# A change to a kernel

A Trainium2 kernel in raw Bass. Each change is traced through the code before it is run; then its result is given, and at the end why.

## The inputs

From the reference program:

~~~python
kernel_name = 'mk_early_fusion_d1_tok_img768_r4_8f9491'
~~~

The reference program's inputs, by name, type and shape:

~~~text
x: float32 [32, 3, 224, 224]
txt: float32 [32, 128, 192]
L0_tok_ln_gamma: float32 [3840]
L0_tok_ln_beta: float32 [3840]
L0_tok_W: float32 [3840, 192]
L0_tok_b: float32 [192]
L0_attn_W_attn: float32 [192, 576]
L0_attn_b_attn: float32 [576]
L0_attn_W_proj: float32 [192, 192]
L0_attn_b_proj: float32 [192]
L0_ffn_switch_w: float32 [192, 8]
L0_ffn_switch_b: float32 [8]
L0_ffn_w1: float32 [8, 192, 768]
L0_ffn_b1: float32 [8, 768]
L0_ffn_w2: float32 [8, 768, 192]
L0_ffn_b2: float32 [8, 192]
~~~

## The kernel

This version passes the check below. Parts that the changes do not touch are left out, as marked.

~~~python
from contextlib import ExitStack
import concourse.bass as bass
from concourse import mybir
F32 = mybir.dt.float32
F32R = mybir.dt.float32r
BF16 = mybir.dt.bfloat16
F16 = mybir.dt.float16
I32 = mybir.dt.int32
ALU = mybir.AluOpType
ACT = mybir.ActivationFunctionType
AX_X = mybir.AxisListType.X
D = 192
HC = D // 2
HEADS, HD = 12, 16
HG = HEADS // 2
EXPERTS, FF = 8, 768
FCH = FF // 128
PIX, PCH = 121, 8
NPATCH, NTXT = 196, 128
T = NPATCH + NTXT
HT = T // 3
ROWS = [HT, HT, HT]
OFF = [0, HT, 2 * HT]
PATCHES = [HT, NPATCH - HT]
LEAD = HT - PATCHES[1]
PADDED = 2 * HT
WIN = 64
QB = 54
PLACE = 200
NBLK = T // QB
KW = QB + WIN - 1
PAD = WIN - 1
VTOK = 2 * QB
VD = HEADS * (HD + 1)
ORDER = [0, 3, 1, 4, 2, 5]
RG = HG // 2
PAIRS = NBLK // 2
GROUPS = 2 * RG
UNITS = PAIRS * RG
# ... lines 40 to 42 left out
VDX = VD + EXPERTS
DX = D + EXPERTS
# ... lines 45 to 49 left out
C_ID = 0
# ... lines 51 to 53 left out
C_EOFF = C_TOK + 3
# ... lines 55 to 61 stand in the diff
M_IX = M_MT + 3 * QB
MASKS = M_IX + KW
def cut(ap):
    return ap.bitcast(F32R)
# ... lines 66 to 68 left out
def build(nc, x, txt, wtok, gam, bet, btok, wattn, battn, wproj, bproj, wsw, bsw, w1, b1, w2, b2, const, numbers, out):
    NB = x.shape[0]
# ... lines 71 to 77 left out
    CW = C_KI + NTP
    with ExitStack() as ctx:
        def sb(name, shape, dt=F32):
            return ctx.enter_context(nc.sbuf_tensor(name, shape, dt))
        def sem(name):
            return ctx.enter_context(nc.semaphore(name))
        cst = sb("cst", [128, CW])
        ident = cst[:, C_ID:C_ID + 128]
        ones = sb("ones", [128, 128])
        onesb = sb("onesb", [128, 128], BF16)
# ... lines 88 to 106 left out
        rec = sb("rec", [128, HEADS])
# ... lines 108 to 118 left out
        OHb = sb("OHb", [128, 3, EXPERTS], BF16)
        POS = sb("POS", [128, 3, EXPERTS])
        SLF = sb("SLF", [128, 3])
        SLI = sb("SLI", [128, 3], I32)
        BASE = sb("BASE", [128, EXPERTS])
# ... lines 124 to 157 left out
        def front(name, shape):
            return front_turn.enter_context(nc.sbuf_tensor(name, shape, F32))
# ... lines 160 to 163 left out
        XTH = front("XTH", [HC + 1, 2, T])
        XTL = front("XTL", [HC, 2, T])
        WAH = front("WAH", [HC + 1, 2, 2 * D])
        WAL = front("WAL", [HC + 1, 2, 2 * D])
# ... lines 168 to 172 left out
        def batch(name, shape, dt=F32):
            return batch_turn.enter_context(nc.sbuf_tensor(name, shape, dt))
# ... lines 175 to 182 left out
        utrib = batch("utrib", [128, 128], BF16)
        mqb = batch("mqb", [2 * QB, 4, KW], BF16)
        MM = batch("MM", [KW + 1, NBLK, 2 * HG, QB], BF16)
# ... lines 186 to 199 left out
        ssq = batch("ssq", [PIX, PADDED])
        H = batch("H", [128, 3, D])
# ... lines 202 to 217 stand in the diff
        PME = batch("PME", [128, EXPERTS, TILES])
# ... lines 219 to 226 left out
        QD = arena[0:HC, 0:4 * T].rearrange("p (s g t) -> p s g t", s=2, g=2)
# ... lines 228 to 245 left out
        ST = banks("ST", [128, RG, 512])
        G = banks("G", [128, 4, 512])
        Y = banks("Y", [128, 512])
# ... lines 249 to 258 left out
        s_exp = sem("s_exp")
# ... lines 260 to 269 stand in the diff
        p_set = sem("p_set")
        p_tok = sem("p_tok")
        p_xt = sem("p_xt")
        p_qkv = sem("p_qkv")
        p_st = sem("p_st")
# ... lines 275 to 277 left out
        p_smax = sem("p_smax")
        p_sw = sem("p_sw")
        p_mt = sem("p_mt")
# ... lines 281 to 286 left out
        a_sq = sem("a_sq")
# ... lines 288 to 293 stand in the diff
        a_yt = sem("a_yt")
# ... lines 295 to 303 left out
        d_xt = sem("d_xt")
# ... lines 305 to 309 left out
        d_norm = sem("d_norm")
        d_h2 = sem("d_h2")
# ... lines 312 to 314 left out
        d_max = sem("d_max")
# ... lines 316 to 322 stand in the diff
        d_tab = sem("d_tab")
# ... lines 324 to 332 left out
        c_back = sem("c_back")
        c_sq = sem("c_sq")
        c_route = sem("c_route")
        c_srch = sem("c_srch")
        c_moe = sem("c_moe")
        g_set = sem("g_set")
        g_we = sem("g_we")
        g_te = sem("g_te")
        g_il = sem("g_il")
# ... lines 342 to 355 left out
                 for c in range(2) for e in range(0, EXPERTS, 2)]
# ... lines 357 to 363 stand in the diff
        @block.sync
        def _(sp):
            def load_txt(i):
                words = txt[bass.ds(i, 1), :, :].rearrange("o t d -> t (o d)")
                sp.dma_start(H[PATCHES[1]:HT, 1, :], words[0:LEAD, :]).then_inc(s_txt, 16)
                sp.dma_start(H[0:HT, 2, :], words[LEAD:NTXT, :]).then_inc(s_txt, 16)
            def load_img(i):
                sp.dma_start(img[:, :, :], x[bass.ds(i, 1), :, :, :].rearrange("o p k n -> p (o k) n")).then_inc(
                    s_img, 16)
# ... lines 373 to 386 left out
            sp.dma_start(WVV[HC:HC + 1, 1, :, 0:HD],
                         battn[2 * D:3 * D].rearrange("(o h d) -> o h d", o=1, d=HD)).then_inc(s_set, 16)
            sp.dma_start(WP[0:HC, :, 0:D], wproj.rearrange("(c k) n -> k c n", c=2)).then_inc(s_set, 16)
            sp.dma_start(WP[HC:HC + 1, 1, 0:D], bproj.rearrange("(o d) -> o d", o=1)).then_inc(s_set, 16)
            sp.dma_start(SBB[:, :], bsw.partition_broadcast(128)).then_inc(s_set, 16)
# ... lines 392 to 412 stand in the diff
                for par, rows, before in ((0, QB, PAD), (1, VTOK, KW - VTOK)):
# ... lines 414 to 431 stand in the diff
            sp.wait_ge(s_pd, 16)
# ... lines 433 to 460 left out
        @block.gpsimd
# ... lines 462 to 468 stand in the diff
            gp.wait_ge(s_cst, 16 * 5)
            for s, place in ((3, WTM2), (4, WTM3)):
                gp.wait_ge(s_ws[s], 16)
                nc.gpsimd.tensor_tensor(place[:, :, :], WS[:, s, :, :], GM[:, s, :].unsqueeze(2).broadcast_to(
                    [PIX, PCH, D]), ALU.mult).then_inc(g_we, 1)
# ... lines 474 to 482 stand in the diff
                    [KW + 1, 2 * HG, QB])).then_inc(g_set, 1)
            gp.wait_ge(g_set, SETS)
# ... lines 485 to 497 left out
            def second(a):
                gp.wait_ge(d_mv2, a + 1)
                nc.gpsimd.tensor_tensor(ve2[:, :], ROW[:, :, DX + 1], epsc[:, :], ALU.add).then_inc(g_e2, 1)
                gp.wait_ge(g_e2, a + 1)
                nc.gpsimd.tensor_tensor(ROW[:, :, DX + 1], ve2[:, :], neghalf[:, :], ALU.pow).then_inc(g_r2, 1)
            def scatter(a):
                gp.wait_ge(d_row, a + 1)
                hold()
                for j in range(3):
                    gp.indirect_dma_start(XS[:, :], bass.IndirectOffsetOnAxis(ap=SLI[0:ROWS[j], j:j + 1], axis=0),
                                          ROW[0:ROWS[j], j, :], None, bounds_check=DUMMY - 1,
                                          oob_is_err=False).then_inc(s_scat, 16)
            def image_low(i):
                gp.wait_ge(a_ih, i + 1)
                if not (isinstance(i, int) and i == 0):
# ... lines 513 to 535 stand in the diff
            def factors(k, u):
                pm, base = RT[:, u, DX + 2:DX + 3], k * KEEP
                gp.wait_ge(d_cmp, k + 1)
                nc.gpsimd.tensor_tensor(at[:, u, :], at[:, u, :], among[:, u, :], ALU.mult).then_inc(g_keep, 1)
# ... lines 540 to 569 left out
        def _(act):
            copy = nc.scalar.copy
            def square(i):
                act.wait_ge(s_img, 16 * (i + 1))
                if not (isinstance(i, int) and i == 0):
                    act.wait_ge(d_sq, i)
                nc.scalar.activation(sq[:, :, :], img[:, :, :], ACT.Square).then_inc(a_sq, 1)
# ... lines 577 to 582 stand in the diff
                if j == 2:
                    act.wait_ge(p_pv, 3 * a + 1)
                elif j == 0 and not (isinstance(a, int) and a == 0):
                    act.wait_ge(p_pv, 3 * a)
                nc.scalar.activation(PR[:, j % 2, :, :, :, :, :].rearrange("p m o g s q -> p m (o g s q)"),
                                     ST[0:KW, :, 0:8 * QB], ACT.Exp).then_inc(a_exp, 1)
            def y_turned(a, j):
# ... lines 590 to 629 stand in the diff
                    act.wait_ge(d_h2, 3 * i)
                act.wait_ge(d_xn, i + 1)
                copy(R[:, :, 0:D], H[:, :, :]).then_inc(a_r, 1)
# ... lines 633 to 669 stand in the diff
            act.wait_ge(d_sw, 1)
            for high, weights in ((WAH, WA), (WVH, WV)):
                for c in range(2):
                    copy(cut(high[0:HC + c, c, :]), weights[0:HC + c, c, :]).then_inc(a_wh, 1)
            act.wait_ge(d_we, 1)
# ... lines 675 to 688 stand in the diff
            act.wait_ge(s_scat, 48 * NB)
# ... lines 690 to 724 left out
        def _(pe):
            mm = nc.tensor.matmul
            def halves(o, lhs, rhs):
                mm(o, lhs(0, HC), rhs(0, HC), start=True, stop=False)
                return mm(o, lhs(1, HC + 1), rhs(1, HC + 1), start=False, stop=True)
            def tokens(i, j, chunks):
# ... lines 731 to 787 stand in the diff
                    mm(ST[0:2 * QB, r, 0:4 * KW], identb[0:2 * QB, 0:2 * QB],
                       mqb[:, 2 * min(u, 1):2 * min(u, 1) + 2, :].unsqueeze(2).broadcast_to([2 * QB, 2, 2, KW]),
                       start=True, stop=True, skip_group_check=True)
                for m in range(4):
                    t, g = 2 * u + m // 2, m % 2
                    for r in range(RG):
                        last = mm(ST[0:2 * QB, r, KW * m:KW * m + KW],
                                  QDb[32 * r:32 * r + 32, g, t, :, :].rearrange("p s q -> p (s q)"),
                                  KTb[32 * r:32 * r + 32, g, QB * t:QB * t + KW],
# ... lines 797 to 818 stand in the diff
                            last = mm(ST[0:KW, r, place:place + 2 * QB], KT[32 * r:32 * r + 32, g, QB * t:QB * t + KW],
                                      QD[32 * r:32 * r + 32, :, g, QB * t:QB * t + QB],
                                      start=False, stop=True, skip_group_check=True)
                last.then_inc(p_st, 1)
            def weighted(a, j):
# ... lines 824 to 920 stand in the diff
            for c in range(2):
# ... lines 922 to 945 left out
            for c in range(2):
                for half in range(2):
                    last = mm(ST[0:HC + c, 1, EXPERTS * c:EXPERTS * (c + 1)], WPT[:, half, c, 0:HC + c],
# ... lines 949 to 960 stand in the diff
            steps = TAU_STEPS + IDX_STEPS
# ... lines 962 to 1031 left out
        def _(dve):
            class Chain:
                def __init__(self, s, base=0):
                    self.s, self.base, self.n = s, base, 0
                def __call__(self, ins):
                    self.n += 1
                    ins.then_inc(self.s, 1)
                    dve.wait_ge(self.s, self.base + self.n)
# ... lines 1040 to 1046 stand in the diff
            v.memset(BASE[:, :], 0.0)
# ... lines 1048 to 1107 left out
            last.then_inc(d_sw, 1)
# ... lines 1109 to 1115 stand in the diff
                v.scalar_tensor_tensor(tvar[:, :, :], patches[:, :, D + 2:D + 3], 1.0 / PATCH_DIM, msq[:, :, :],
                                       ALU.mult, ALU.subtract).then_inc(d_tvar, 1)
# ... lines 1118 to 1138 left out
            def normed(i):
                dve.wait_ge(d_mv, i + 1)
                dve.wait_ge(g_r1, i + 1)
                if not (isinstance(i, int) and i == 0):
                    dve.wait_ge(p_xt, 2 * i)
                for j in range(3):
                    last = v.tensor_scalar(XN[:, j, :], H[:, j, :], MV[:, j, 0:1], rstd1[:, j:j + 1],
                                           ALU.subtract, ALU.mult)
                last.then_inc(d_xn, 1)
            def squares(i):
# ... lines 1149 to 1153 left out
                s(v.tensor_tensor(sq[:, 0:2, :], sq[:, 0:2, :], sq[:, 2:4, :], ALU.add))
# ... lines 1155 to 1172 stand in the diff
                    dve.wait_ge(p_yt, 3 * a + 1)
                elif j == 0 and not (isinstance(a, int) and a == 0):
                    dve.wait_ge(p_yt, 3 * a)
                yv = Y[:, 0:HEADS * (HD + 1)].rearrange("p (h d) -> p h d", h=HEADS)
                link(v.reciprocal(rec[:, :], yv[:, :, HD]))
                v.tensor_tensor(ysb[:, j % 2, :].rearrange("p (h d) -> p h d", h=HEADS), yv[:, :, 0:HD],
                                rec[:, :].unsqueeze(2).broadcast_to([128, HEADS, HD]), ALU.mult).then_inc(d_norm, 1)
            def second(a, j):
                first = isinstance(a, int) and a == 0
                if j == 0:
                    if not first:
                        dve.wait_ge(s_scat, 48 * a)
# ... lines 1185 to 1191 stand in the diff
                for j in range(3):
# ... lines 1193 to 1226 left out
            def place(a, link):
                dve.wait_ge(a_el, a + 1)
                link(v.tensor_reduce(ES[:, :], EL[:, :, :], AX_X, ALU.add))
# ... lines 1230 to 1238 stand in the diff
                link(v.tensor_reduce(SLF[:, :], POS[:, :, :], AX_X, ALU.add))
# ... lines 1240 to 1243 left out
                v.tensor_scalar(TK[:, :], TK[:, :], float(T), None, ALU.add).then_inc(d_row, 1)
# ... lines 1245 to 1299 stand in the diff
            body(NB + 1, False, False, True, False)
# ... lines 1301 to 1434 left out
def _constants(np, nb, times):
# ... lines 1436 to 1455 left out
    c[:, C_EOFF:C_EOFF + EXPERTS] = e * (nb * T + 128)
# ... lines 1457 to 1462 stand in the diff
# ... lines 1463 to 1465 left out
def kernel(**inputs):
# ... lines 1467 to 1477 left out
    patches = padded[:, cc, yy, xx].reshape(nb, PIX, PCH, NPATCH)
# ... lines 1479 to 1496 left out
~~~

## The check

Each version is built for the chip and then run in the instruction-level simulator with its race detector on. The run must end, and the outputs must be finite and agree with the reference within bounds. A version can fail by a data race, a semaphore race, a deadlock, NaN or inf, wrong values, a read of memory that it has not written, or a refusal by the build. The simulator fills memory that was never written with NaN and refuses most reads of bytes that still belong to an earlier tile.

## Change 1, to the kernel above

~~~diff
--- before.py
+++ after.py
@@ -55,7 +55,8 @@
 C_W8 = C_EOFF + EXPERTS
 C_EI = C_W8 + EXPERTS
 C_CNT = C_EI + EXPERTS
-C_KI = C_CNT + 1
+C_QM = C_CNT + 1
+C_KI = C_QM + 2
 M_UT = 0
 M_MQ = M_UT + 128
 M_MT = M_MQ + 3 * KW
@@ -202,16 +203,14 @@
         R = batch("R", [128, 3, DX])
         TMP = batch("TMP", [HT, 2, D])
         XN = batch("XN", [128, 3, D])
-        QS = batch("QS", [HC, 2, T])
-        QSb = batch("QSb", [HC, 2, T], BF16)
         KT = batch("KT", [HC, 2, PAD + T])
         KTb = batch("KTb", [HC, 2, PAD + T], BF16)
         QDb = batch("QDb", [HC, 2, NBLK, 2, QB], BF16)
         VT = batch("VT", [VTOK, 3, VDX])
         V = batch("V", [KW, NBLK, VD])
-        MX80 = batch("MX80", [2 * QB, 80])
-        M = MX80[:, 0:NBLK * GROUPS].rearrange("p (u t m g) -> p u t m g", u=PAIRS, t=2, m=RG)
-        mT = batch("mT", [NBLK * GROUPS, 2 * QB], BF16)
+        MX80 = batch("MX80", [2 * QB, PAIRS, 80])
+        M = MX80[:, :, 0:2 * GROUPS].rearrange("p u (t m g) -> p u t m g", t=2, m=RG)
+        mT = batch("mT", [2 * GROUPS, PAIRS, 2 * QB], BF16)
         ysb = batch("ysb", [128, 2, D])
         YT = batch("YT", [HC + 1, 2, T])
         ROW = batch("ROW", [128, 3, RW])
@@ -260,10 +259,8 @@
         s_w2 = sem("s_w2")
         s_img = sem("s_img")
         s_txt = sem("s_txt")
-        s_qd = sem("s_qd")
-        s_qdb = sem("s_qdb")
         s_v = sem("s_v")
-        s_mrow = sem("s_mrow")
+        s_mrow = [sem(f"s_mrow{u}") for u in range(PAIRS)]
         s_pd = sem("s_pd")
         s_px = sem("s_px")
         s_scat = sem("s_scat")
@@ -288,6 +285,7 @@
         a_wh = sem("a_wh")
         a_ih = sem("a_ih")
         a_xt = sem("a_xt")
+        a_qb = sem("a_qb")
         a_qk = sem("a_qk")
         a_v = sem("a_v")
         a_exp = sem("a_exp")
@@ -316,7 +314,7 @@
         d_ls = sem("d_ls")
         d_log = sem("d_log")
         d_oh = sem("d_oh")
-        d_mt = sem("d_mt")
+        d_mt = [sem(f"d_mt{u}") for u in range(PAIRS)]
         d_pref = sem("d_pref")
         d_row = sem("d_row")
         d_cn = sem("d_cn")
@@ -357,7 +355,7 @@
         parts += [(W2HL[:, e, :, 0, :], W2HL[:, e, :, 1, :], W2[:, e, :, 1, :]) for e in range(EXPERTS)]
         block = ctx.enter_context(nc.Block())
         SET_LOADS = 9
-        SETS = 8 + NBLK
+        SETS = 6 + NBLK
         SHIFTS = [3, 4, 0, 1, 2]
         EXP_LOADS = 5
         KEEP = 4
@@ -392,21 +390,14 @@
             sp.dma_start(B2[:, :, :], b2.partition_broadcast(128)).then_inc(s_set, 16)
             sp.wait_ge(d_set, 1)
             load_txt(0)
-            def front(i, more):
-                if more:
-                    sp.wait_ge(a_sq, i + 1)
-                    sp.wait_ge(a_ih, i + 1)
-                    sp.wait_ge(g_il, i + 1)
-                    load_img(i + 1)
-                sp.wait_ge(a_qk, 4 * i + 2)
-                for a in range(HG):
-                    sp.dma_start(QDb[HD * a:HD * a + HD, :, :, a % 2, :],
-                                 QSb[HD * a:HD * a + HD, :, :].rearrange("p g (t q) -> p g t q", q=QB)).then_inc(
-                                     s_qdb, 16)
-                if not (isinstance(i, int) and i == 0):
-                    sp.wait_ge(p_st, 3 * i)
-                for a in range(HG):
-                    sp.dma_start(QD[HD * a:HD * a + HD, a % 2, :, :], QS[HD * a:HD * a + HD, :, :]).then_inc(s_qd, 16)
+            def next_img(i):
+                sp.wait_ge(a_sq, i)
+                sp.wait_ge(a_ih, i)
+                sp.wait_ge(g_il, i)
+                load_img(i)
+            def body(i, more, more2):
+                if more2:
+                    next_img(i + 2)
                 if not (isinstance(i, int) and i == 0):
                     sp.wait_ge(p_pv, 3 * i)
                 sp.wait_ge(a_v, 2 * i + 2)
@@ -414,18 +405,22 @@
                     win = V[:, :, :].rearrange("p (s w) d -> p w s d", w=2)
                     sp.dma_start(win[before:KW, par, :, :], VT[0:rows, :, 0:VD]).then_inc(s_v, 16)
                     sp.dma_start(win[0:before, par, 1:3, :], VT[VTOK - before:VTOK, 0:2, 0:VD]).then_inc(s_v, 16)
-                sp.wait_ge(d_mt, i + 1)
-                sp.dma_start(MM[KW:KW + 1, :, :, :].rearrange("o t h q -> o (t h q)").rearrange(
-                    "o (m q) -> o m q", q=2 * QB), mT[:, :]).then_inc(s_mrow, 16)
+                def max_row(u):
+                    sp.wait_ge(d_mt[u], i + 1)
+                    sp.dma_start(MM[KW:KW + 1, 2 * u:2 * u + 2, :, :].rearrange("o t h q -> o (t h q)").rearrange(
+                        "o (m q) -> o m q", q=2 * QB), mT[:, u, :]).then_inc(s_mrow[u], 16)
+                max_row(0)
+                max_row(1)
                 if more:
                     sp.wait_ge(a_r, i + 1)
                     load_txt(i + 1)
-            front(0, NB > 1)
-            if NB > 2:
-                with sp.Fori(1, NB - 1) as i:
-                    front(i, True)
-            if NB > 1:
-                front(NB - 1, False)
+                max_row(2)
+            next_img(1)
+            body(0, True, True)
+            with sp.Fori(1, NB - 2) as i:
+                body(i, True, True)
+            body(NB - 2, True, False)
+            body(NB - 1, False, False)
             sp.wait_ge(d_row, NB)
             sp.dma_start(PD.rearrange("e p g -> p e g"), PME[:, :, :]).then_inc(s_pd, 16)
             sp.dma_start(TX, numbers).then_inc(s_px, 16)
@@ -462,7 +457,6 @@
         def _(gp):
             nc.gpsimd.memset(neghalf[:, :], -0.5).then_inc(g_set, 1)
             nc.gpsimd.memset(epsc[:, :], EPS).then_inc(g_set, 1)
-            nc.gpsimd.memset(QDb[:, :, :, :, :], 0.0).then_inc(g_set, 1)
             nc.gpsimd.memset(KT[:, :, :], 0.0).then_inc(g_set, 1)
             nc.gpsimd.memset(KTb[:, :, :], 0.0).then_inc(g_set, 1)
             nc.gpsimd.memset(V[:, :, :], 1.0).then_inc(g_set, 1)
@@ -474,9 +468,8 @@
             gp.wait_ge(g_we, 2)
             nc.gpsimd.tensor_tensor(WTM2[:, :, :], WTM2[:, :, :], WTM3[:, :, :], ALU.add).then_inc(g_we, 1)
             gp.wait_ge(g_we, 3)
-            nc.gpsimd.memset(QD[:, :, :, :], 0.0).then_inc(g_set, 1)
             nc.gpsimd.memset(YT[HC:HC + 1, :, :], 1.0).then_inc(g_set, 1)
-            gp.wait_ge(g_set, 8)
+            gp.wait_ge(g_set, 6)
             for t in range(NBLK):
                 at_mask = M_MT + QB * min(t, 2)
                 nc.gpsimd.tensor_copy(MM[:, t, :, :], masks[0:KW + 1, at_mask:at_mask + QB].unsqueeze(1).broadcast_to(
@@ -513,23 +506,26 @@
                     gp.wait_ge(p_tok, i)
                 nc.gpsimd.tensor_tensor(cut(imgL[:, :, 0:NPATCH]), img[:, :, :], imgH[:, :, 0:NPATCH],
                                         ALU.subtract).then_inc(g_il, 1)
+            def body(i, back, do_route, more, more2):
+                if do_route:
+                    scatter(i - 2)
+                if back:
+                    second(i - 1)
+                if more:
+                    front(i + 1)
+                if more2:
+                    image_low(i + 2)
             image_low(0)
             front(0)
             image_low(1)
-            front(1)
-            image_low(2)
-            second(0)
-            with gp.Fori(2, NB - 1) as i:
-                front(i)
-                image_low(i + 1)
-                scatter(i - 2)
-                second(i - 1)
-            front(NB - 1)
-            scatter(NB - 3)
-            second(NB - 2)
-            scatter(NB - 2)
-            second(NB - 1)
-            scatter(NB - 1)
+            body(0, False, False, True, True)
+            body(1, True, False, True, True)
+            with gp.Fori(2, NB - 2) as i:
+                body(i, True, True, True, True)
+            body(NB - 2, True, True, True, False)
+            body(NB - 1, True, True, False, False)
+            body(NB, True, True, False, False)
+            body(NB + 1, False, True, False, False)
             for n, (high, low, weights) in enumerate(parts):
                 gp.wait_ge(a_split, n + 1)
                 nc.gpsimd.tensor_tensor(cut(low), weights, high, ALU.subtract).then_inc(g_split, 1)
@@ -577,6 +573,7 @@
             def image_high(i):
                 if not (isinstance(i, int) and i == 0):
                     act.wait_ge(p_tok, i)
+                act.wait_ge(s_img, 16 * (i + 1))
                 copy(cut(imgH[:, :, 0:NPATCH]), img[:, :, :]).then_inc(a_ih, 1)
             def exps(a, j):
                 act.wait_ge(p_st, 3 * a + j + 1)
@@ -590,40 +587,46 @@
                 act.wait_ge(p_yt, 3 * a + j + 1)
                 if j == 0 and not (isinstance(a, int) and a == 0):
                     act.wait_ge(p_proj, 3 * a)
+                place = G[0:HC, 0, :] if j == 0 else ST[0:HC, j - 1, :]
                 for c in range(2):
-                    last = copy(YT[0:HC, c, :].rearrange("p (s j q) -> p s j q", s=2, j=3)[:, :, j, :],
-                                G[0:HC, 0, 128 * c:128 * c + 128].rearrange("p (s q) -> p s q", s=2)[:, :, 0:QB])
+                    last = copy(YT[0:HC, c, 2 * QB * j:2 * QB * j + 2 * QB].rearrange("p (s q) -> p s q", s=2),
+                                place[:, 128 * c:128 * c + 128].rearrange("p (s q) -> p s q", s=2)[:, :, 0:QB])
                 last.then_inc(a_yt, 1)
             def x_turned(i):
                 if not (isinstance(i, int) and i == 0):
                     act.wait_ge(p_qkv, 6 * i)
                 for c in range(2):
                     act.wait_ge(p_xt, 2 * i + c + 1)
-                    copy(cut(XTH[0:HC, c, :]), G[0:HC, 1 + c, 0:T]).then_inc(a_xt, 1)
+                    copy(cut(XTH[0:HC, c, :]), G[0:HC, 2 + c, 0:T]).then_inc(a_xt, 1)
             def queries_keys(i):
                 first = isinstance(i, int) and i == 0
                 if not first:
-                    act.wait_ge(s_qd, 16 * HG * i)
-                    act.wait_ge(s_qdb, 16 * HG * i)
-                for g in range(2):
-                    act.wait_ge(p_qkv, 6 * i + g + 1)
-                    bank = 3 * g
-                    act.mul(QS[:, g, :], G[0:HC, bank, 0:T], HD ** -0.5)
-                    act.mul(QSb[:, g, :], G[0:HC, bank, 0:T], HD ** -0.5).then_inc(a_qk, 1)
+                    act.wait_ge(p_smax, UNITS * i)
                 for g in range(2):
                     act.wait_ge(p_qkv, 6 * i + g + 3)
-                    if g == 0 and not first:
-                        act.wait_ge(p_st, 3 * i)
-                        act.wait_ge(p_smax, UNITS * i)
-                    copy(KT[0:HC, g, PAD:PAD + T], G[0:HC, 1 + g, 0:T])
-                    copy(KTb[:, g, PAD:PAD + T], G[0:HC, 1 + g, 0:T]).then_inc(a_qk, 1)
+                    for w in range(2):
+                        nc.scalar.activation(QDb[:, g, :, w, :], G[0:HC, 2 + g, 0:T].rearrange("p (t q) -> p t q", q=QB),
+                                       ACT.Identity, scale=cst[0:HC, C_QM + w:C_QM + w + 1])
+                for g in range(2):
+                    act.wait_ge(p_qkv, 6 * i + g + 5)
+                    last = copy(KTb[:, g, PAD:PAD + T], G[0:HC, g, 0:T])
+                last.then_inc(a_qb, 1)
+                if not first:
+                    act.wait_ge(p_st, 3 * i)
+                for g in (1, 0):
+                    copy(KT[0:HC, g, PAD:PAD + T], G[0:HC, g, 0:T]).then_inc(a_qk, 1)
+                for g in range(2):
+                    for w in range(2):
+                        last = nc.scalar.activation(QD[:, w, g, :], G[0:HC, 2 + g, 0:T], ACT.Identity,
+                                              scale=cst[0:HC, C_QM + w:C_QM + w + 1])
+                    last.then_inc(a_qk, 1)
             def values(i, n):
                 m0, m1 = ((0, 2), (2, 3))[n]
                 if n == 0 and not (isinstance(i, int) and i == 0):
                     act.wait_ge(s_v, 64 * i)
                     act.wait_ge(d_rx, i)
-                act.wait_ge(p_qkv, 6 * i + n + 5)
-                copy(VT[:, m0:m1, :], G[0:VTOK, (3, 1)[n], 0:(m1 - m0) * VDX].rearrange("p (m d) -> p m d", d=VDX)).then_inc(
+                act.wait_ge(p_qkv, 6 * i + n + 1)
+                copy(VT[:, m0:m1, :], G[0:VTOK, n, 0:(m1 - m0) * VDX].rearrange("p (m d) -> p m d", d=VDX)).then_inc(
                     a_v, 1)
             def residual(i, back):
                 if back:
@@ -633,37 +636,30 @@
             def router_exp(a):
                 act.wait_ge(d_ls, a + 1)
                 nc.scalar.activation(EL[:, :, :], LS[:, :, :], ACT.Exp).then_inc(a_el, 1)
-            def body(i, front, back, route, more):
+            def body(i, front, back, route, more, more2):
                 b, c = i - 1, i - 2
-                if back:
-                    exps(b, 0)
-                if more and back:
-                    square(i + 1)
-                if back:
-                    exps(b, 1)
-                if more and back:
-                    image_high(i + 1)
-                if back:
-                    exps(b, 2)
-                    y_turned(b, 0)
                 if front:
                     x_turned(i)
-                    queries_keys(i)
-                if more and not back:
+                if more:
                     square(i + 1)
-                    image_high(i + 1)
+                if front:
+                    values(i, 0)
+                    values(i, 1)
                 if back:
                     y_turned(b, 1)
+                    y_turned(b, 2)
                 if route:
                     router_exp(c)
                 if front:
-                    values(i, 0)
-                if back:
-                    y_turned(b, 2)
+                    queries_keys(i)
+                    residual(i, back)
+                    exps(i, 0)
+                if more2:
+                    image_high(i + 2)
                 if front:
-                    values(i, 1)
-                    residual(i, back)
-            act.wait_ge(s_img, 16)
+                    exps(i, 1)
+                    exps(i, 2)
+                    y_turned(i, 0)
             image_high(0)
             act.wait_ge(d_set, 1)
             act.wait_ge(s_set, 16 * SET_LOADS)
@@ -675,14 +671,15 @@
             copy(cut(WEH[:, :, :]), WE[:, :, :]).then_inc(a_wh, 1)
             act.wait_ge(g_set, SETS)
             square(0)
-            body(0, True, False, False, True)
-            body(1, True, True, False, True)
-            body(2, True, True, True, True)
-            with act.Fori(3, NB - 1) as i:
-                body(i, True, True, True, True)
-            body(NB - 1, True, True, True, False)
-            body(NB, False, True, True, False)
-            body(NB + 1, False, False, True, False)
+            image_high(1)
+            body(0, True, False, False, True, True)
+            body(1, True, True, False, True, True)
+            with act.Fori(2, NB - 2) as i:
+                body(i, True, True, True, True, True)
+            body(NB - 2, True, True, True, True, False)
+            body(NB - 1, True, True, True, False, False)
+            body(NB, False, True, True, False, False)
+            body(NB + 1, False, False, True, False, False)
             act.wait_ge(s_exp, 16 * EXP_LOADS)
             act.wait_ge(s_set, 16 * SET_LOADS)
             act.wait_ge(d_row, NB)
@@ -731,57 +728,61 @@
                 if j == 0 and chunks[0] == 0:
                     pe.wait_ge(g_il, i + 1)
                     if not (isinstance(i, int) and i == 0):
-                        pe.wait_ge(a_v, 2 * i - 1)
+                        pe.wait_ge(a_qk, 4 * i - 3)
                 for k in chunks:
                     for a, w in ((imgH, WEH), (imgH, WEL), (imgL, WEH)):
-                        mm(G[0:HT, 3, PLACE * j:PLACE * j + D + 2], cut(a[:, k, HT * j:HT * j + HT]), cut(w[:, k, :]),
+                        mm(G[0:HT, 1, PLACE * j:PLACE * j + D + 2], cut(a[:, k, HT * j:HT * j + HT]), cut(w[:, k, :]),
                            start=(k == 0 and a is imgH and w is WEH), stop=(k == PCH - 1 and a is imgL))
             def patch_squares(i):
                 pe.wait_ge(d_sq, i + 1)
                 for j in range(2):
-                    last = mm(G[0:HT, 3, PLACE * j + D + 2:PLACE * j + D + 3], ssq[:, HT * j:HT * j + HT],
+                    last = mm(G[0:HT, 1, PLACE * j + D + 2:PLACE * j + D + 3], ssq[:, HT * j:HT * j + HT],
                               cst[0:PIX, C_CNT:C_CNT + 1], start=True, stop=True)
                 last.then_inc(p_tok, 1)
             def x_turn(i, back):
                 pe.wait_ge(d_tok, i + 1)
                 pe.wait_ge(d_xn, i + 1)
                 if not (isinstance(i, int) and i == 0):
-                    pe.wait_ge(a_v, 2 * i)
+                    pe.wait_ge(a_qk, 4 * i)
+                    if not (isinstance(i, int) and i == 1):
+                        pe.wait_ge(d_h2, 3 * (i - 1))
                 for c in range(2):
                     for j in range(3):
-                        last = nc.tensor.transpose(G[0:HC, 1 + c, OFF[j]:OFF[j] + ROWS[j]],
+                        last = nc.tensor.transpose(G[0:HC, 2 + c, OFF[j]:OFF[j] + ROWS[j]],
                                                    XN[0:ROWS[j], j, c * HC:(c + 1) * HC],
                                                    ident[0:ROWS[j], 0:ROWS[j]])
                     last.then_inc(p_xt, 1)
             SPLIT = [(XTH, 0, c, HC + c) for c in range(2)] + [(XTH, 1, c, HC + c) for c in range(2)] + [
                 (XTL, 0, c, HC) for c in range(2)]
-            def project_qk(i, back):
-                pe.wait_ge(a_xt, 2 * i + 2)
-                for n in range(4):
-                    bank = (0, 3, 1, 2)[n]
-                    if n == 0 and back:
+            def project_qk(i, n):
+                bank = (2, 3, 0, 1)[n]
+                if n == 0:
+                    pe.wait_ge(d_xt, 2 * i + 2)
+                if n >= 2:
+                    pe.wait_ge(a_v, 2 * i + n - 1)
+                for m, (xs, part, c, r) in enumerate(SPLIT):
+                    last = mm(G[0:HC, bank, 0:T], cut((WAH, WAL)[part][0:r, c, HC * n:HC * n + HC]),
+                              cut(xs[0:r, c, :]), start=(m == 0), stop=(m == len(SPLIT) - 1))
+                last.then_inc(p_qkv, 1)
+            def project_v(i, m, back):
+                if m == 0:
+                    pe.wait_ge(a_xt, 2 * i + 2)
+                    if back:
                         pe.wait_ge(a_yt, 3 * (i - 1) + 1)
-                    for m, (xs, part, c, r) in enumerate(SPLIT):
-                        if n == 0 and xs is XTL:
-                            pe.wait_ge(d_xt, 2 * i + c + 1)
-                        last = mm(G[0:HC, bank, 0:T], cut((WAH, WAL)[part][0:r, c, HC * n:HC * n + HC]),
-                                  cut(xs[0:r, c, :]), start=(m == 0), stop=(m == len(SPLIT) - 1))
-                    last.then_inc(p_qkv, 1)
-            def project_v(i, m):
-                n = m // 2
-                pe.wait_ge(a_qk, 4 * i + 2 + n)
                 for k, (xs, part, c, r) in enumerate(SPLIT):
-                    last = mm(G[0:VTOK, (3, 1)[n], VDX * (m % 2):VDX * (m % 2) + VDX],
+                    if m == 0 and xs is XTL:
+                        pe.wait_ge(d_xt, 2 * i + c + 1)
+                    last = mm(G[0:VTOK, m // 2, VDX * (m % 2):VDX * (m % 2) + VDX],
                               cut(xs[0:r, c, VTOK * m:VTOK * (m + 1)]), cut((WVH, WVL)[part][0:r, c, :]),
                               start=(k == 0), stop=(k == len(SPLIT) - 1))
                 if m > 0:
                     last.then_inc(p_qkv, 1)
             def maxima(i, u, back):
                 if u == 0:
-                    pe.wait_ge(s_qdb, 16 * HG * (i + 1))
-                    pe.wait_ge(a_qk, 4 * i + 4)
+                    pe.wait_ge(a_qb, i + 1)
                     if back:
                         pe.wait_ge(a_exp, 3 * i)
+                        pe.wait_ge(a_yt, 3 * i)
                 for r in range(RG):
                     if u > 0:
                         pe.wait_ge(d_max, UNITS * i + RG * (u - 1) + r + 1)
@@ -797,22 +798,28 @@
                                   start=False, stop=True, skip_group_check=True)
                         if m == 3:
                             last.then_inc(p_smax, 1)
-            def max_turn(i):
-                pe.wait_ge(d_max, UNITS * i + UNITS)
-                nc.tensor.transpose(ST[0:80, 1, 0:2 * QB], MX80[:, :], ident[0:2 * QB, 0:2 * QB]).then_inc(p_mt, 1)
+            def max_turn(i, u, route):
+                pe.wait_ge(d_max, UNITS * i + RG * (u + 1))
+                if u > 0:
+                    pe.wait_ge(d_mt[u - 1], i + 1)
+                elif route:
+                    pe.wait_ge(d_pref, i - 1)
+                elif not (isinstance(i, int) and i == 0):
+                    pe.wait_ge(d_norm, 3 * i)
+                nc.tensor.transpose(Y[0:80, 0:2 * QB], MX80[:, u, :], ident[0:2 * QB, 0:2 * QB]).then_inc(p_mt, 1)
             def scores(a, j):
                 if j == 0:
-                    pe.wait_ge(s_qd, 16 * HG * (a + 1))
-                    pe.wait_ge(s_mrow, 16 * (a + 1))
+                    pe.wait_ge(a_qk, 4 * a + 4)
                     pe.wait_ge(d_max, UNITS * a + UNITS)
                 else:
                     pe.wait_ge(a_exp, 3 * a + j)
+                pe.wait_ge(s_mrow[j], 16 * (a + 1))
                 for r in range(RG):
                     mm(ST[0:KW, r, 0:8 * QB], identx[:, :],
-                       MM[:, j:NBLK:PAIRS, 4 * r:4 * r + 4, :].rearrange("p t h q -> p t (h q)"),
+                       MM[:, 2 * j:2 * j + 2, 4 * r:4 * r + 4, :].rearrange("p t h q -> p t (h q)"),
                        start=True, stop=True, skip_group_check=True)
                 for s in range(2):
-                    t = j + PAIRS * s
+                    t = 2 * j + s
                     for g in range(2):
                         for r in range(RG):
                             place = 2 * QB * (2 * s + g)
@@ -824,97 +831,89 @@
                 pe.wait_ge(a_exp, 3 * a + j + 1)
                 if j == 0:
                     pe.wait_ge(s_v, 64 * (a + 1))
+                    pe.wait_ge(d_mt[2], a + 1)
                 if not (j == 0 and isinstance(a, int) and a == 0):
                     pe.wait_ge(d_norm, 3 * a + j)
                 for h in range(HEADS):
                     for s in range(2):
                         last = mm(Y[64 * s:64 * s + QB, (HD + 1) * h:(HD + 1) * (h + 1)],
                                   PR[:, j % 2, h % HG // 2, s, h // HG, h % 2, :],
-                                  V[:, j + PAIRS * s, (HD + 1) * h:(HD + 1) * (h + 1)],
+                                  V[:, 2 * j + s, (HD + 1) * h:(HD + 1) * (h + 1)],
                                   start=True, stop=True)
                 last.then_inc(p_pv, 1)
             def y_turn(a, j):
                 pe.wait_ge(d_norm, 3 * a + j + 1)
+                if j == 0 and not (isinstance(a, int) and a == 0):
+                    pe.wait_ge(d_h2, 3 * a - 2)
+                place = G[0:HC, 0, :] if j == 0 else ST[0:HC, j - 1, :]
                 for c in range(2):
-                    last = nc.tensor.transpose(G[0:HC, 0, 128 * c:128 * c + 118], ysb[0:118, j % 2, c * HC:(c + 1) * HC],
+                    last = nc.tensor.transpose(place[:, 128 * c:128 * c + 118], ysb[0:118, j % 2, c * HC:(c + 1) * HC],
                                                ident[0:118, 0:118])
                 last.then_inc(p_yt, 1)
-            def project_out(a, j, front, route):
-                if j == 0:
-                    pe.wait_ge(a_yt, 3 * a + 3)
-                    if route:
-                        pe.wait_ge(d_pref, a)
-                if j == 2 and front:
-                    pe.wait_ge(a_v, 2 * (a + 1) + 2)
-                halves(G[0:ROWS[j], (2, 0, 1)[j], 0:DX], lambda c, r: YT[0:r, c, OFF[j]:OFF[j] + ROWS[j]],
+            def project_out(a, j, front):
+                pe.wait_ge(a_yt, 3 * a + j + 1)
+                if front:
+                    pe.wait_ge(a_qk, 4 * (a + 1) + 2 + j)
+                halves(G[0:ROWS[j], (0, 2, 3)[j], 0:DX], lambda c, r: YT[0:r, c, OFF[j]:OFF[j] + ROWS[j]],
                        lambda c, r: WP[0:r, c, :]).then_inc(p_proj, 1)
-            def prefixes(a):
-                pe.wait_ge(d_h2, 3 * a + 3)
+            def prefixes(a, last_one):
+                if not last_one:
+                    pe.wait_ge(d_norm, 3 * a + 6)
                 pe.wait_ge(d_oh, a + 1)
                 for j in range(3):
                     for m in range(j):
-                        mm(G[:, 2, 8 * j:8 * j + 8], onesb[0:ROWS[m], :], OHb[0:ROWS[m], m, :],
+                        mm(Y[:, 8 * j:8 * j + 8], onesb[0:ROWS[m], :], OHb[0:ROWS[m], m, :],
                            start=(m == 0), stop=False)
-                    mm(G[:, 2, 8 * j:8 * j + 8], utrib[0:ROWS[j], :], OHb[0:ROWS[j], j, :], start=(j == 0), stop=True)
+                    mm(Y[:, 8 * j:8 * j + 8], utrib[0:ROWS[j], :], OHb[0:ROWS[j], j, :], start=(j == 0), stop=True)
                 for j in range(3):
-                    last = mm(G[:, 2, 24:32], onesb[0:ROWS[j], :], OHb[0:ROWS[j], j, :], start=(j == 0), stop=(j == 2))
+                    last = mm(Y[:, 24:32], onesb[0:ROWS[j], :], OHb[0:ROWS[j], j, :], start=(j == 0), stop=(j == 2))
                 last.then_inc(p_pref, 1)
-            def body(i, front, back, route):
+            def body(i, front, back, route, more):
                 b, c = i - 1, i - 2
-                if front:
-                    tokens(i, 0, range(0, 2))
-                if back:
-                    max_turn(b)
-                if front:
-                    tokens(i, 0, range(2, PCH))
-                    tokens(i, 1, range(0, 4))
-                if back:
-                    scores(b, 0)
-                if front:
-                    tokens(i, 1, range(4, PCH))
-                    patch_squares(i)
-                if back:
-                    scores(b, 1)
-                    weighted(b, 0)
-                    scores(b, 2)
-                    weighted(b, 1)
-                    if not (isinstance(b, int) and b == 0):
-                        pe.wait_ge(d_h2, 3 * b)
-                    y_turn(b, 0)
                 if front:
                     x_turn(i, back)
                 if back:
                     weighted(b, 2)
                 if front:
-                    project_qk(i, back)
+                    for m in range(3):
+                        project_v(i, m, back)
                 if back:
-                    if front:
-                        pe.wait_ge(a_qk, 4 * i + 1)
-                    else:
-                        pe.wait_ge(a_yt, 3 * b + 1)
                     y_turn(b, 1)
-                if front:
-                    project_v(i, 0)
-                if route:
-                    if front:
-                        pe.wait_ge(a_qk, 4 * i + 4)
-                    prefixes(c)
-                if front:
-                    maxima(i, 0, back)
-                    project_v(i, 1)
-                if back:
-                    pe.wait_ge(a_yt, 3 * b + 2)
                     y_turn(b, 2)
                 if front:
+                    project_qk(i, 0)
+                if route:
+                    prefixes(c, not back)
+                if front:
+                    for n in range(1, 4):
+                        project_qk(i, n)
+                    maxima(i, 0, back)
+                if more:
+                    tokens(i + 1, 0, range(0, 6))
+                if front:
+                    max_turn(i, 0, route)
                     maxima(i, 1, back)
-                    project_v(i, 2)
-                if back:
-                    project_out(b, 0, front, route)
+                if more:
+                    tokens(i + 1, 0, range(6, PCH))
+                    tokens(i + 1, 1, range(0, 3))
                 if front:
+                    max_turn(i, 1, route)
                     maxima(i, 2, back)
                 if back:
-                    project_out(b, 1, front, route)
-                    project_out(b, 2, front, route)
+                    for j in range(3):
+                        project_out(b, j, front)
+                if front:
+                    scores(i, 0)
+                    max_turn(i, 2, route)
+                if more:
+                    tokens(i + 1, 1, range(3, PCH))
+                    patch_squares(i + 1)
+                if front:
+                    scores(i, 1)
+                    weighted(i, 0)
+                    scores(i, 2)
+                    weighted(i, 1)
+                    y_turn(i, 0)
             pe.wait_ge(s_cst, 16 * 5)
             pe.wait_ge(d_set, 1)
             pe.wait_ge(s_sw, 16)
@@ -949,12 +948,16 @@
                               WV[0:HC, half, VD:VDX], start=(half == 0), stop=(half == 1))
             last.then_inc(p_sw, 1)
             pe.wait_ge(d_sw, 3)
-            body(0, True, False, False)
-            body(1, True, True, False)
-            with pe.Fori(2, NB) as i:
-                body(i, True, True, True)
-            body(NB, False, True, True)
-            body(NB + 1, False, False, True)
+            for j in range(2):
+                tokens(0, j, range(0, PCH))
+            patch_squares(0)
+            body(0, True, False, False, True)
+            body(1, True, True, False, True)
+            with pe.Fori(2, NB - 1) as i:
+                body(i, True, True, True, True)
+            body(NB - 1, True, True, True, False)
+            body(NB, False, True, True, False)
+            body(NB + 1, False, False, True, False)
             with pe.Fori(0, TAU_STEPS + IDX_STEPS) as n:
                 pe.wait_ge(d_cn, n + 1)
                 mm(TX2[:, 0, 0:1], blkh[:, :], CN[:, :], start=True, stop=True).then_inc(p_cnt, 1)
@@ -1040,7 +1043,7 @@
             v = nc.vector
             FRONT, BACK, ROUTE = 4, 4, 13
             v.memset(H[:, :, :], 0.0)
-            v.memset(MX80[:, :], 0.0)
+            v.memset(MX80[:, :, :], 0.0)
             v.memset(ones[:, :], 1.0)
             v.memset(ROW[:, :, :], 0.0)
             v.memset(Y[:, :], 1.0)
@@ -1109,7 +1112,7 @@
             def front(i):
                 link = Chain(c_front, i * FRONT)
                 first = isinstance(i, int) and i == 0
-                patches = G[0:HT, 3, 0:2 * PLACE].rearrange("p (j d) -> p j d", j=2)
+                patches = G[0:HT, 1, 0:2 * PLACE].rearrange("p (j d) -> p j d", j=2)
                 dve.wait_ge(p_tok, i + 1)
                 link(v.tensor_scalar(negmu[:, :, :], patches[:, :, D:D + 1], -1.0 / PATCH_DIM, None, ALU.mult))
                 link(v.tensor_tensor(msq[:, :, :], negmu[:, :, :], negmu[:, :, :], ALU.mult))
@@ -1155,18 +1158,18 @@
                 v.tensor_tensor(ssq[:, 0:NPATCH], sq[:, 0, :], sq[:, 1, :], ALU.add).then_inc(d_sq, 1)
             def maxima(i, u):
                 first = isinstance(i, int) and i == 0
-                if u == 0 and not first:
-                    dve.wait_ge(p_mt, i)
+                if not first:
+                    dve.wait_ge(p_mt, 3 * (i - 1) + u + 1)
                 for r in range(RG):
                     dve.wait_ge(p_smax, UNITS * i + RG * u + r + 1)
                     v.tensor_reduce(M[:, u, :, r, :],
                                     ST[0:2 * QB, r, 0:4 * KW].rearrange("p (t g k) -> p t g k", t=2, g=2),
                                     AX_X, ALU.max, negate=True).then_inc(d_max, 1)
-            def max_rows(i):
-                dve.wait_ge(p_mt, i + 1)
+            def max_rows(i, u):
+                dve.wait_ge(p_mt, 3 * i + u + 1)
                 if not (isinstance(i, int) and i == 0):
-                    dve.wait_ge(s_mrow, 16 * i)
-                v.tensor_copy(mT[:, :], ST[0:NBLK * GROUPS, 1, 0:2 * QB]).then_inc(d_mt, 1)
+                    dve.wait_ge(s_mrow[u], 16 * i)
+                v.tensor_copy(mT[:, u, :], Y[0:2 * GROUPS, 0:2 * QB]).then_inc(d_mt[u], 1)
             def normalise(a, j, link):
                 dve.wait_ge(p_pv, 3 * a + j + 1)
                 if j == 2:
@@ -1185,7 +1188,7 @@
                     dve.wait_ge(a_r, a + 1)
                     dve.wait_ge(d_rx, a + 1)
                 dve.wait_ge(p_proj, 3 * a + j + 1)
-                v.tensor_tensor(ROW[0:ROWS[j], j, 0:DX], G[0:ROWS[j], (2, 0, 1)[j], 0:DX], R[0:ROWS[j], j, :],
+                v.tensor_tensor(ROW[0:ROWS[j], j, 0:DX], G[0:ROWS[j], (0, 2, 3)[j], 0:DX], R[0:ROWS[j], j, :],
                                 ALU.add).then_inc(d_h2, 1)
             def second_statistics(a, link):
                 dve.wait_ge(d_h2, 3 * a + 3)
@@ -1230,9 +1233,9 @@
                 link(v.reciprocal(ROW[:, :, DX + 2], ES[:, :]))
                 dve.wait_ge(p_pref, a + 1)
                 dve.wait_ge(d_oh, a + 1)
-                link(v.tensor_tensor(POS[:, :, :], G[:, 2, 0:24].rearrange("p (j e) -> p j e", j=3),
+                link(v.tensor_tensor(POS[:, :, :], Y[:, 0:24].rearrange("p (j e) -> p j e", j=3),
                                      per_expert(BASE[:, :]), ALU.add))
-                v.tensor_tensor(BASE[:, :], BASE[:, :], G[:, 2, 24:32], ALU.add).then_inc(d_pref, 1)
+                v.tensor_tensor(BASE[:, :], BASE[:, :], Y[:, 24:32], ALU.add).then_inc(d_pref, 1)
                 dve.wait_ge(d_pref, a + 1)
                 link(v.tensor_tensor(POS[:, :, :], POS[:, :, :], per_expert(cst[:, C_EOFF:C_EOFF + 8]), ALU.add))
                 link(v.tensor_tensor(POS[:, :, :], POS[:, :, :], OH[:, :, :], ALU.mult))
@@ -1245,55 +1248,53 @@
                 dve.wait_ge(d_row, a + 1)
             def body(i, do_front, back, do_route, more):
                 b, c = i - 1, i - 2
-                link, rlink = Chain(c_back, b * BACK), Chain(c_route, c * ROUTE)
-                if do_front:
-                    front(i)
-                if back:
-                    normalise(b, 0, link)
-                if do_front:
-                    normed(i)
-                if back:
-                    normalise(b, 1, link)
+                link, rlink = Chain(c_back, b * BACK + 2 if back else 0), Chain(c_route, c * ROUTE)
                 if do_front:
                     x_low(i)
                 if back:
                     normalise(b, 2, link)
                 if do_route:
                     route(c, rlink)
+                    place(c, rlink)
+                    assert rlink.n == ROUTE
                 if more:
                     squares(i + 1)
-                if do_route:
-                    place(c, rlink)
-                    assert rlink.n == ROUTE
                 if do_front:
                     maxima(i, 0)
+                    max_rows(i, 0)
                     maxima(i, 1)
-                if back:
-                    second(b, 0)
-                if do_front:
+                    max_rows(i, 1)
                     maxima(i, 2)
                 if back:
-                    second(b, 1)
-                    second(b, 2)
+                    for j in range(3):
+                        second(b, j)
                 if do_front:
-                    max_rows(i)
+                    max_rows(i, 2)
                 if back:
                     second_statistics(b, link)
-                    assert link.n == BACK
                 if do_front:
                     residual_logits(i)
+                if more:
+                    front(i + 1)
+                if do_front:
+                    normalise(i, 0, link)
+                if more:
+                    normed(i + 1)
+                if do_front:
+                    normalise(i, 1, link)
             def x_low(i):
                 for c in range(2):
                     dve.wait_ge(a_xt, 2 * i + c + 1)
                     if c == 0 and not (isinstance(i, int) and i == 0):
                         dve.wait_ge(p_qkv, 6 * i)
-                    v.tensor_tensor(cut(XTL[:, c, :]), G[0:HC, 1 + c, 0:T], XTH[0:HC, c, :], ALU.subtract).then_inc(
+                    v.tensor_tensor(cut(XTL[:, c, :]), G[0:HC, 2 + c, 0:T], XTH[0:HC, c, :], ALU.subtract).then_inc(
                         d_xt, 1)
             squares(0)
+            front(0)
+            normed(0)
             body(0, True, False, False, True)
             body(1, True, True, False, True)
-            body(2, True, True, True, True)
-            with dve.Fori(3, NB - 1) as i:
+            with dve.Fori(2, NB - 1) as i:
                 body(i, True, True, True, True)
             body(NB - 1, True, True, True, False)
             body(NB, False, True, True, False)
@@ -1457,6 +1458,8 @@
     c[:, C_W8:C_W8 + EXPERTS] = EXPERTS - e
     c[:, C_EI:C_EI + EXPERTS] = e
     c[0:PIX, C_CNT] = times
+    for w in range(2):
+        c[:, C_QM + w] = (p[:, 0] // HD % 2 == w) * HD ** -0.5
     c[:, C_KI:] = np.arange(n_tiles)
     return np.concatenate([m, c], 1)
 def _numbers(np, nb):
~~~

### Trace

1. The diff, hunk by hunk.
 - Constants: `C_QM` takes two columns and `C_KI` moves by 2.
 - Buffers: `QS`/`QSb` go. `MX80` becomes [108, 3, 80], `M` a view of columns 0:12 per u, `mT` [12, 3, 108].
 - Semaphores: `s_qd`, `s_qdb` removed; `s_mrow` and `d_mt` become lists of three; `a_qb` new; `SETS` = 6 + NBLK.
 - sp: `next_img`, `body`, `max_row(u)`; no QD/QDb DMAs.
 - gp: memsets of QDb and QD removed; bodies rescheduled.
 - ACT: masked writes of `QDb`/`QD`, K from G banks 0/1, Q from 2/3, V from 0/1, `YT` from G0 or ST0/ST1.
 - PE: tokens in G1, x turn in G2/G3, `max_turn` and `prefixes` in Y, window pairs 2j, 2j+1.
 - DVE: `max_rows(i, u)` from Y, `place` from Y, new order and a new Chain base.
 - `_constants`: fills `C_QM`.

2. Sizes: T=324, QB=54, KW=117, HC=96, VD=204, PAIRS=3, RG=3, GROUPS=6, UNITS=9. Row t*6+2r+g of `mT` holds 108 = (s, q). `MM[KW:KW+1, 2u:2u+2]` has 2*12*54 = 1296 = 12*108 words, with h = 4r+2g+s. Scores place block 2*QB*(2s+g), which matches t(h q). The layouts agree.

3. Are the removed zeroes missed? `QDb[:, g, :, w, :]` and `QD[:, w, g, :]` are written for both w on all 96 partitions, with scale 0.25 or 0 by `p // HD % 2 == w`. This equals the old placement of head a at slot a % 2. gp increments g_set for neghalf, epsc, KT, KTb, V, YT: 6, then 6 for MM, so 12 = SETS. Both close.

4. Do Q and K overwrite operands in use? QDb/KTb wait `p_smax, UNITS*i`; KT/QD wait `p_st, 3*i`. Readers wait `a_qb, i+1` and `a_qk, 4*a+4`. Ordered.

5. G banks, middle trip i.
 - G1: V part 2, K half 1, tokens(i+1). Tokens wait `a_qk` 4(i+1)-3 = 4i+1, the copy of KT g=1. `x_turn` waits d_tok before V reuses G1.
 - G0: V waits a_yt 3(i-1)+1; K half 0 waits a_v 2i+1; `project_out(b,0)` waits a_qk 4i+2; `y_turn(i,0)` waits d_h2 3i-2, the read by second(b,0).
 - G2/G3: x_turn waits a_qk 4i and d_h2 3(i-1); queries wait d_xt 2i+2 and, through project_v, a_xt 2i+2; project_out waits 4i+3 and 4i+4.
 - In body(NB) no a_qk wait stands, but `y_turn(b,2)` waits for d_norm of the DVE's body NB, which follows second(NB-2). Ordered too.

6. ST banks: could y_turn(b,1) into ST0 meet exps(b,2)? `weighted(b, 2)` precedes it and waits a_exp 3b+3. The next maxima wait a_exp 3i and a_yt 3i. Not a race.

7. Possible cycle: ACT holds exps(i,1) behind image_high(i+2), which needs s_img 16(i+3) and p_tok i+2. sp issues that load at the head of body(i), after square(i+1), which ACT runs early. `patch_squares(i+1)` precedes scores(i,1). sp's `max_row(2)` sits behind a_r i+1; residual(i) needs d_h2 3i, from project_out before scores(i,0). DVE order second(b), max_rows(i,2), front(i+1), normalise(i,0) fits the PE's. No cycle.

8. Chain base: body 0 has two links (normalise 0 and 1), values 1, 2. Body 1 starts at 0*4+2 = 2 and adds normalise(0,2), statistics, two normalises: 6. Body 2 starts at 6. It agrees.

9. Y ordering: `max_turn(i,0)` waits d_pref i-1 or d_norm 3i; u=1,2 wait d_mt[u-1]; weighted(i,0) waits d_mt[2]; prefixes wait d_norm 3a+6 = 3i. The accesses are ordered.

10. Y contents are a different question. What do the rows that `weighted` does not write hold? It writes `Y[64 * s:64 * s + QB, ...]`: rows 0..53 and 64..117. Rows 54..63 relied on `v.memset(Y[:, :], 1.0)`. `normalise` takes all 128 partitions: `v.reciprocal(rec[:, :], yv[:, :, HD])`, then multiplies `yv[:, :, 0:HD]` into ysb.

11. `max_turn` now writes `nc.tensor.transpose(Y[0:80, 0:2 * QB], MX80[:, u, :], ...)`. Output row = MX80 column. Columns 12..79 of each u are never written after `v.memset(MX80[:, :, :], 0.0)`, since `M` covers 0:12. So Y rows 54..63, columns 0..107, become 0.0. Before the change this transpose went to ST bank 1 and left Y's ones alone.

12. Trip i=0: max_turn(0,0..2) run before weighted(0,0), which waits `d_mt[2], 1`. weighted(0,0) leaves rows 54..63 untouched; PSUM data there stays 0. normalise(0,0) reads denominators at columns 17h+16: 16, 33, 50, 67, 84, 101 lie below 108. Each reciprocal is 1/0 = inf for heads 0..5 in rows 54..63. The numerators in columns 0..15, 17..32 and so on are 0, and 0*inf = NaN goes to `ysb[54:64, 0, 0:96]`.

13. Does a line discard those rows? `y_turn(a, j)` reads `ysb[0:118, j % 2, c * HC:(c + 1) * HC]` with ident[0:118, 0:118], so partitions 54..63 are among the contracted ones. The Trainium skill gives the PE transpose as out = in.T @ identity. Taken as products, NaN*0 is NaN in every column of that channel, and YT gets NaN through the kept columns 0..53 and 64..117. A pure move would leave NaN only in columns 54..63, which ACT skips, but inf and NaN still arise on the way in rec and ysb.

14. Later trips repeat it: max_turn(i,u) rewrites the zeroes on every image. In later trips `prefixes` also puts counts into Y[:, 0:32] on all rows, but rows 12..79 are then zeroed again by max_turn.

15. Weighing: waits, banks, counts and layouts close. The one surviving fault does not depend on the schedule: zero padding from MX80 replaces the ones in Y rows 54..63, and the first normalise makes inf and NaN there. The forecast is non-finite values, with a small reserve for a transpose that only moves data and a checker that looks at outputs alone.

Verdict before the run: it produces NaN or inf (chance of passing: 17 in 100).

### Result

The version produced NaN or inf.

~~~text
NonfiniteError: rec has 960 nonfinite elements, 3.90625%
~~~

## Trying a fix

Steps 11 and 12 found this: 10 rows, 6 heads and 16 broadcast columns make 960 of 128*12*16 `rec` values, or 3.90625%. The repair must spare idle denominators. `prefixes` threatens column 16 of rows 118..127 likewise, so both users of Y move past column 203.

~~~diff
--- before.py
+++ after.py
@@ -807,5 +807,6 @@
                 elif not (isinstance(i, int) and i == 0):
                     pe.wait_ge(d_norm, 3 * i)
-                nc.tensor.transpose(Y[0:80, 0:2 * QB], MX80[:, u, :], ident[0:2 * QB, 0:2 * QB]).then_inc(p_mt, 1)
+                nc.tensor.transpose(Y[0:80, 256:256 + 2 * QB], MX80[:, u, :],
+                                    ident[0:2 * QB, 0:2 * QB]).then_inc(p_mt, 1)
             def scores(a, j):
                 if j == 0:
@@ -863,9 +864,10 @@
                 for j in range(3):
                     for m in range(j):
-                        mm(Y[:, 8 * j:8 * j + 8], onesb[0:ROWS[m], :], OHb[0:ROWS[m], m, :],
+                        mm(Y[:, 256 + 8 * j:264 + 8 * j], onesb[0:ROWS[m], :], OHb[0:ROWS[m], m, :],
                            start=(m == 0), stop=False)
-                    mm(Y[:, 8 * j:8 * j + 8], utrib[0:ROWS[j], :], OHb[0:ROWS[j], j, :], start=(j == 0), stop=True)
+                    mm(Y[:, 256 + 8 * j:264 + 8 * j], utrib[0:ROWS[j], :], OHb[0:ROWS[j], j, :],
+                       start=(j == 0), stop=True)
                 for j in range(3):
-                    last = mm(Y[:, 24:32], onesb[0:ROWS[j], :], OHb[0:ROWS[j], j, :], start=(j == 0), stop=(j == 2))
+                    last = mm(Y[:, 280:288], onesb[0:ROWS[j], :], OHb[0:ROWS[j], j, :], start=(j == 0), stop=(j == 2))
                 last.then_inc(p_pref, 1)
             def body(i, front, back, route, more):
@@ -1170,5 +1172,5 @@
                 if not (isinstance(i, int) and i == 0):
                     dve.wait_ge(s_mrow[u], 16 * i)
-                v.tensor_copy(mT[:, u, :], Y[0:2 * GROUPS, 0:2 * QB]).then_inc(d_mt[u], 1)
+                v.tensor_copy(mT[:, u, :], Y[0:2 * GROUPS, 256:256 + 2 * QB]).then_inc(d_mt[u], 1)
             def normalise(a, j, link):
                 dve.wait_ge(p_pv, 3 * a + j + 1)
@@ -1234,7 +1236,7 @@
                 dve.wait_ge(p_pref, a + 1)
                 dve.wait_ge(d_oh, a + 1)
-                link(v.tensor_tensor(POS[:, :, :], Y[:, 0:24].rearrange("p (j e) -> p j e", j=3),
+                link(v.tensor_tensor(POS[:, :, :], Y[:, 256:280].rearrange("p (j e) -> p j e", j=3),
                                      per_expert(BASE[:, :]), ALU.add))
-                v.tensor_tensor(BASE[:, :], BASE[:, :], Y[:, 24:32], ALU.add).then_inc(d_pref, 1)
+                v.tensor_tensor(BASE[:, :], BASE[:, :], Y[:, 280:288], ALU.add).then_inc(d_pref, 1)
                 dve.wait_ge(d_pref, a + 1)
                 link(v.tensor_tensor(POS[:, :, :], POS[:, :, :], per_expert(cst[:, C_EOFF:C_EOFF + 8]), ALU.add))
~~~

`weighted` and `normalise` use only columns 0..203, so the ones in idle rows survive every image. The turn ends at column 363 and the prefixes at 287, inside the 512 words of Y. Readers move with writers and no count or wait changes. The prefix groups keep their order and start flags. The first failure came early in the pipeline, so a later race or bank conflict, perhaps resting on a left-out line, may still show; that is the main risk. Chance of passing: 82 in 100.

The patched version passed the check.

The run confirms that non-finite values no longer arise once both helpers leave columns 0..203, and that no later race or deadlock was hidden; the patched version was not run on a chip. The patch cures the fault and gives up no overlap and no part of the change, only spare columns of Y. No run tested the transpose and prefix hunks apart, so the danger of the prefixes in column 16 is not proven.

## Why change 1 failed

The deciding rule comes from the code: rows of Y that `weighted` skips keep whatever last filled them, and `normalise` divides on all 128 rows. Before the change the maxima transpose went to ST bank 1 and the prefixes to G bank 2, so `v.memset(Y[:, :], 1.0)` protected the skipped denominators.

On a chip the zeros reach the reciprocal in the same way; no run here settles what it returns for 0 or whether the transpose carries a NaN into the kept columns.

The trace in hindsight. Steps 10 to 12 decided it, and they hold. Step 15's "one surviving fault" goes too far: step 14 saw that `prefixes` puts counts on all rows, yet the trace did not follow rows 118..127, which neither `max_turn` nor `weighted` rewrites. Column 16 there is a denominator, and a count of 0 in it would also give inf. No run showed that case; the patched version removes it. The failing run settles that inf arises in rec itself. It leaves open step 13's doubt whether the transpose spreads NaN, since the run stopped earlier. The order argued in steps 4 to 9 is kept in the patched version, whose pass agrees with it in the simulator.

To carry over. When a helper's output is moved into columns that another step reads over all partitions, list the rows the real producer skips and check which value the helper, its padding included, now leaves there, above all under a reciprocal.
